# A change to a kernel

A Trainium2 kernel in raw Bass. Each change is traced through the code before it is run; then its result is given, and at the end why.

## The reference

~~~python
import numpy as np
import jax
import jax.numpy as jnp
def _softmax(x, axis=-1):
    return jax.nn.softmax(x, axis=axis)
def _gelu(x):
    return jax.nn.gelu(x, approximate=True)
def _silu(x):
    return jax.nn.silu(x)
def _sigmoid(x):
    return jax.nn.sigmoid(x)
def _layernorm(x, axis=-1, eps=1e-05):
    m = jnp.mean(x, axis=axis, keepdims=True)
    v = jnp.var(x, axis=axis, keepdims=True)
    return (x - m) / jnp.sqrt(v + eps)
def _scatter_add(tgt, idx, src, axis=0):
    return tgt.at[idx].add(src)
def _segment_sum(src, seg, n):
    return jax.ops.segment_sum(src, seg, n)
kernel_name = 'mk_prb_d1_jaxref_r4_628b53'
def setup_inputs(seed: int=0):
    np.random.seed(seed)
    _w = jnp.asarray
    def _L0_attn_setup():
        import jax, jax.numpy as jnp
        import numpy as np
        import math
        E = 512
        H = 16
        D = E // H
        def _alibi_slopes(n):
            def pow2_slopes(n):
                start = 2 ** (-2 ** (-(math.log2(n) - 3)))
                return [start * start ** i for i in range(n)]
            if math.log2(n).is_integer():
                return pow2_slopes(n)
            c = 2 ** math.floor(math.log2(n))
            return pow2_slopes(c) + _alibi_slopes(2 * c)[::2][:n - c]
        def _alibi_bias(seq_len):
            slopes = jnp.asarray(_alibi_slopes(H), dtype=jnp.float32)
            pos = jnp.arange(seq_len)
            rel = jnp.abs(pos[None, :] - pos[:, None]).astype(jnp.float32)
            return -slopes[:, None, None] * rel[None, :, :]
        key = jax.random.key(seed)
        ks = jax.random.split(key, 5)
        B, S = (2, 512)
        scale = 1.0 / math.sqrt(E)
        x = jax.random.normal(ks[0], (B, S, E), dtype=jnp.float32)
        Wq = jax.random.normal(ks[1], (E, E), dtype=jnp.float32) * scale
        Wk = jax.random.normal(ks[2], (E, E), dtype=jnp.float32) * scale
        Wv = jax.random.normal(ks[3], (E, E), dtype=jnp.float32) * scale
        Wo = jax.random.normal(ks[4], (E, E), dtype=jnp.float32) * scale
        z = jnp.zeros((E,), dtype=jnp.float32)
        return {'x': x, 'Wq': Wq, 'bq': z, 'Wk': Wk, 'bk': z, 'Wv': Wv, 'bv': z, 'Wo': Wo, 'bo': z}
    _L0_attn_in = _L0_attn_setup()
    def _L0_ffn_setup():
        import jax, jax.numpy as jnp
        import numpy as np
        TOP_K = 2
        key = jax.random.key(seed)
        k1, k2, k3, k4 = jax.random.split(key, 4)
        B, S, H, I, E = (2, 256, 512, 352, 8)
        hidden_states = jax.random.normal(k1, (B, S, H), dtype=jnp.float32)
        gate_w = jax.random.normal(k2, (E, H), dtype=jnp.float32) * (1.0 / np.sqrt(H))
        w1 = jax.random.normal(k3, (E, 2 * I, H), dtype=jnp.float32) * (1.0 / np.sqrt(H))
        w2 = jax.random.normal(k4, (E, H, I), dtype=jnp.float32) * (1.0 / np.sqrt(I))
        return {'hidden_states': hidden_states, 'gate_w': gate_w, 'w1': w1, 'w2': w2}
    _L0_ffn_in = _L0_ffn_setup()
    _d = {'L0_attn_x': _L0_attn_in['x'], 'L0_attn_Wq': _L0_attn_in['Wq'], 'L0_attn_bq': _L0_attn_in['bq'], 'L0_attn_Wk': _L0_attn_in['Wk'], 'L0_attn_bk': _L0_attn_in['bk'], 'L0_attn_Wv': _L0_attn_in['Wv'], 'L0_attn_bv': _L0_attn_in['bv'], 'L0_attn_Wo': _L0_attn_in['Wo'], 'L0_attn_bo': _L0_attn_in['bo'], 'L0_ffn_gate_w': _L0_ffn_in['gate_w'], 'L0_ffn_w1': _L0_ffn_in['w1'], 'L0_ffn_w2': _L0_ffn_in['w2']}
    _x0 = _d['L0_attn_x']
    _d['L0_attn_x'] = jax.random.normal(jax.random.fold_in(jax.random.key(seed), 1), (4, 1024, 512), dtype=_x0.dtype)
    del _x0
    return _d
def reference(L0_attn_x, L0_attn_Wq, L0_attn_bq, L0_attn_Wk, L0_attn_bk, L0_attn_Wv, L0_attn_bv, L0_attn_Wo, L0_attn_bo, L0_ffn_gate_w, L0_ffn_w1, L0_ffn_w2):
    def _L0_attn_ref(x, Wq, bq, Wk, bk, Wv, bv, Wo, bo):
        import jax, jax.numpy as jnp
        import numpy as np
        import math
        E = 512
        H = 16
        D = E // H
        def _alibi_slopes(n):
            def pow2_slopes(n):
                start = 2 ** (-2 ** (-(math.log2(n) - 3)))
                return [start * start ** i for i in range(n)]
            if math.log2(n).is_integer():
                return pow2_slopes(n)
            c = 2 ** math.floor(math.log2(n))
            return pow2_slopes(c) + _alibi_slopes(2 * c)[::2][:n - c]
        def _alibi_bias(seq_len):
            slopes = jnp.asarray(_alibi_slopes(H), dtype=jnp.float32)
            pos = jnp.arange(seq_len)
            rel = jnp.abs(pos[None, :] - pos[:, None]).astype(jnp.float32)
            return -slopes[:, None, None] * rel[None, :, :]
        B, S, _ = x.shape
        def proj(W, b):
            return (x @ W.T + b).reshape(B, S, H, D).transpose(0, 2, 1, 3)
        q = proj(Wq, bq)
        k = proj(Wk, bk)
        v = proj(Wv, bv)
        scores = jnp.einsum('bhqd,bhkd->bhqk', q, k) / math.sqrt(D)
        causal = jnp.triu(jnp.ones((S, S), dtype=bool), k=1)
        scores = jnp.where(causal[None, None], -jnp.inf, scores)
        scores = scores + _alibi_bias(S)[None]
        probs = jax.nn.softmax(scores, axis=-1)
        out = jnp.einsum('bhqk,bhkd->bhqd', probs, v)
        out = out.transpose(0, 2, 1, 3).reshape(B, S, E)
        return out @ Wo.T + bo
    def _L0_ffn_ref(hidden_states, gate_w, w1, w2):
        import jax, jax.numpy as jnp
        import numpy as np
        TOP_K = 2
        B, S, H = hidden_states.shape
        E = gate_w.shape[0]
        T = B * S
        x = hidden_states.reshape(T, H)
        logits = jnp.einsum('th,eh->te', x, gate_w)
        probs = jax.nn.softmax(logits, axis=-1)
        topw, sel = jax.lax.top_k(probs, TOP_K)
        topw = topw / jnp.sum(topw, axis=-1, keepdims=True)
        combine = jnp.zeros((T, E), dtype=x.dtype).at[jnp.arange(T)[:, None], sel].add(topw)
        gate_up = jnp.einsum('th,eoh->eto', x, w1)
        g, u = jnp.split(gate_up, 2, axis=-1)
        act = jax.nn.silu(g) * u
        expert_out = jnp.einsum('eti,ehi->eth', act, w2)
        out = jnp.einsum('eth,te->th', expert_out, combine)
        return out.reshape(B, S, H)
    x = L0_attn_x
    xn = _layernorm(x, axis=-1)
    x = x + _L0_attn_ref(xn, L0_attn_Wq, L0_attn_bq, L0_attn_Wk, L0_attn_bk, L0_attn_Wv, L0_attn_bv, L0_attn_Wo, L0_attn_bo) + _L0_ffn_ref(xn, L0_ffn_gate_w, L0_ffn_w1, L0_ffn_w2)
    return x
_drawn_inputs = setup_inputs
def setup_inputs(seed=0):
    import zlib
    import numpy as np
    out = dict(_drawn_inputs(seed))
    spreads = {'L0_attn_bq': (0.0, 0.389),
     'L0_attn_bk': (0.0, 0.8),
     'L0_attn_bv': (0.0, 0.1),
     'L0_attn_bo': (0.0, 0.1)}
    factors = {}
    for name, (base, spread) in spreads.items():
        noise = np.random.default_rng([zlib.crc32(name.encode()), seed]).standard_normal(out[name].shape)
        drawn = base * np.exp(spread * noise) if base else spread * noise
        out[name] = jnp.asarray(drawn.astype(out[name].dtype))
    for name, factor in factors.items():
        out[name] = (out[name] * factor).astype(out[name].dtype)
    return out
~~~

## The kernel

This version passes the check below. Parts that the changes do not touch are left out, as marked.

~~~python
import math
from contextlib import ExitStack
import numpy as np
import concourse.bass as bass
from concourse import mybir
P = 128
B, S, E = 4, 1024, 512
NT = B * S // P
H, D = 16, 32
NG = 4
NX, I = 8, 352
NSLOT = (2 * B * S) // P + NX - 1
IC = [128, 128, 96]
F32 = mybir.dt.float32
F16 = mybir.dt.float16
I32 = mybir.dt.int32
U32 = mybir.dt.uint32
ALU = mybir.AluOpType
ACT = mybir.ActivationFunctionType
AX = mybir.AxisListType.X
RMAX = bass.bass_isa.ReduceOp.max
XS = 1024.0
QDOWN = 2.0 ** -6
MASK = -1e30
W1N, W2N = 4 * 2 * I, 3 * E
WEND = NX * (W1N + W2N)
LAG = 4
J_ORDER = [0, 7, 1, 6, 2, 5, 3, 4]
AHEAD = 7
XDEEP = 3
ARENA = 50240
SLOPES = [2.0 ** (-0.5 * (h + 1)) for h in range(H)]
PASS = [(0, 0), (0, 1), (1, 0)]
PAIRS = [slice(0, 3, 2), slice(0, 4, 3), slice(1, 3)]
NU = 128 * B
WCHUNK = [(x, c) for x in range(NX) for c in range(4)] + [(x, 4 + c) for x in range(NX) for c in range(3)]
C_ID, C_U, C_ONE, C_REL, C_IOTA, C_SLOPE, C_ALPHA, C_TAU, C_END = 0, 128, 256, 384, 1408, 1416, 1432, 1436, 1436 + NSLOT
LW, LB, LG, MW, MB_, MG = range(6)
BND, SW, IW, SQ, IQ, SG, IG, CV, SQQ, CK, T0, CO, NQ = range(6, 19)
M1, M2, L1, L2, S1, I1, S2, I2, BA, SA, IA, NG1, GA, IY = range(20, 34)
LWC = 34
LWO, MWO, SWO, IWO = range(40, 44)
def unit(u):
    p, small = u // 8 % 4, u % 2
    return u // 128, u // 32 % 4, p if small else 7 - p, u // 2 % 4, (u // 8) % 2, (u // 32) % 2
def turn_parts(u):
    j = unit(u)[2]
    p = min(j, 7 - j)
    if u % 2:
        return [(0, p + 1, 0, 2)]
    if p == 0:
        return [(0, 4, 1, 1), (4, 8, 5, 1)]
    return [(0, p + 1, 1, 2)] + [(c, min(j + 1, c + 4), p + 1 + c, 1) for c in range(p + 1, j + 1, 4)]
def pv_work(j):
    return ([(kt, 0, 2 * kt, 2 * P) for kt in range(j + 1)]
            + [(kt, P, j + 1 + kt, P) for kt in range(j + 1, 8 - j)])
def half_place(b, half, i):
    return i % 3 if b else half * 4 + i
def half_before(b, half, i):
    if b == 0:
        return None
    if i == 3:
        return b, half, 0
    if half:
        return b, 0, 3 if i == 0 else i
    if b == 1:
        return 0, 0, i
    return b - 1, 1, 3 if i == 0 else i
def out_slot(b, i):
    return i % (6 if b == B - 1 else 2)
def slot_before(b, i):
    n = 6 if b == B - 1 else 2
    if i >= n:
        return b, i - n
    if b == 0 or i >= 2:
        return None
    return b - 1, 6 + i
class Order:
    def __init__(self):
        self.steps, self.total, self.count = [], {}, {}
        self.size = {"S": 2, "T": 2, "O": 1, "M": 2, "Y": 2}
        self.turn = dict.fromkeys(self.size, 0)
        self.bank, self.emptied, self.tenant = {}, {}, {}
    def add(self, kind, *key, sem=None, inc=1):
        self.steps.append((kind, *key))
        if inc:
            name = sem or kind
            self.total[name] = self.total.get(name, 0) + inc
            self.count[(kind, *key)] = name, self.total[name]
    def take(self, name, *key):
        i = self.turn[name] % self.size[name]
        self.turn[name] += 1
        self.bank[key] = i
        self.emptied[key] = self.tenant.get((name, i), [])
    def leave(self, name, key, *steps):
        self.tenant[(name, self.bank[key])] = list(steps)
def plan():
    o = Order()
    add = o.add
    later, held = [], [False]
    load = {"act": 0.0, "dve": 0.0}
    def lock():
        while held[0]:
            yield
        held[0] = True
    def flush():
        while later:
            later.pop(0)()
    def take_m(*key):
        if len(later) > 1:
            flush()
        o.take("M", *key)
    def lighter(n):
        m = max(load.values())
        for e in load:
            load[e] = max(load[e], m - 2.0)
        en = "act" if load["act"] <= load["dve"] else "dve"
        load[en] += 0.19 + n / (1200 if en == "act" else 960)
        return en[0]
    def ln_load(b, half):
        for i in range(4):
            add("xload", b, half, i, sem=f"x{i}{int(not b and half)}", inc=16)
    def ln_stats(b, half):
        for i in range(4):
            add("bn", b, half, i)
            load["dve"] += 0.7
            yield
        add("rsq", b, half)
        add("newton", b, half)
    def ln_tile(b, half, i):
        add("xn", b, half, i)
        add("xnh", b, half, i)
        add("xnl", b, half, i)
        load["dve"] += 0.4
        load["act"] += 0.7
    def ln_turn(b, half, i):
        add("xnd", b, half, i, sem=f"xnd{half_place(b, half, i)}", inc=16)
        key = "xtp", b, half, i
        take_m(*key)
        add(*key)
        def rest():
            en = lighter(512) if b else "a"
            add("xt", b, half, i, en, sem="xt" + en)
            o.count["xt", b, half, i] = o.count["xt", b, half, i, en]
            o.leave("M", key, ("xt", b, half, i))
        later.append(rest)
    def ln_gate(b):
        yield from lock()
        take_m("gate", b)
        for part in range(4):
            if part:
                yield
            add("gate", b, part, inc=part == 3)
        held[0] = False
        def rest():
            add("lg", b)
            o.leave("M", ("gate", b), ("lg", b))
        later.append(rest)
    def proj_qk(b, g, qk, half):
        key = "qk", b, g, qk, half
# ... lines 161 to 167 left out
        def rest():
            add("qk32", b, g, qk, half)
            o.leave("M", key, ("qk32", b, g, qk, half))
            load["act"] += 0.7
            load["dve"] += 0.4
# ... lines 173 to 177 left out
    def stack(b, g):
        for h in range(4):
            add("stack", b, g, h, sem=f"stack{(b * NG + g) % 2}{h}", inc=48)
    def proj_v(b, g, half):
        key = "v", b, g, half
# ... lines 183 to 189 left out
        def rest():
            load["dve"] += 0.7
            add("vsb", b, g, half)
            o.leave("M", key, ("vsb", b, g, half))
        later.append(rest)
    tpv = {}
    def score(u):
        o.take("S", "score", u)
        add("score", u)
        add("mx", u)
        o.leave("S", ("score", u), ("mx", u))
        load["dve"] += 0.14 + P * (unit(u)[2] + 1) / 960
    def exps(u):
        add("exp", u)
        load["act"] += 0.28 + P * (unit(u)[2] + 1) / 1200
    def turned(u):
        for i, (c0, c1, at, gap) in enumerate(turn_parts(u)):
            o.take("T", "tr", u, i)
            add("tr", u, i)
            en = lighter((c1 - c0) * P)
            add("pt", u, i, en, sem="pt" + en)
            o.count["pt", u, i] = o.count["pt", u, i, en]
            o.leave("T", ("tr", u, i), ("pt", u, i))
        if u % 8 == 7:
            add("rx", u)
            load["dve"] += 0.5
    def values(u):
        n = len(pv_work(unit(u)[2]))
        o.take("O", "pv", u)
        for i in range(n):
            add("pv", u, i, inc=i == n - 1)
            if i < 6 and i + 1 < n:
                yield
        o.count["pv", u] = o.count["pv", u, n - 1]
        add("rt", u)
        tpv[u] = True
    def scaled(u):
        tpv.pop(u)
        b, g, j = unit(u)[:3]
        add("rsb", u)
        add("a32", u)
        o.leave("O", ("pv", u), ("a32", u))
        load["act"] += 0.4
        load["dve"] += 0.4
        add("aT", u)
        ready[(b, g, j)] = ready[(b, g, 7 - j)] = now[0] + 2
    ready, now = {}, [0]
    def o_load(b, i):
        add("oload", b, i, sem=f"res{out_slot(b, i)}", inc=16)
        add("xbo", b, i)
    def proj_o(b, i):
        key = "o", b, i
# ... lines 242 to 248 left out
        def rest():
            load["dve"] += 0.7
            add("y", b, i)
            o.leave("M", key, ("y", b, i))
        later.append(rest)
    def o_store(b, i):
        add("ostore", b, i, sem=f"yd{out_slot(b, i)}", inc=16)
    n_raw = [0]
    raw_before = [None, None]
    def w_load(what, i):
        k = n_raw[0] % 2
        n_raw[0] += 1
        add("wload", what, i, sem=f"raw{k}", inc=16)
        o.bank["wload", what, i] = k
        o.emptied["wload", what, i] = raw_before[k]
        raw_before[k] = ("wmax" if what == "max" else "wsl", i)
    def w_max():
        w_load("max", 0)
        w_load("max", 1)
        for i in range(len(WCHUNK)):
            for _ in range(2):
                yield
            add("wmax", i)
            load["dve"] += 0.7
            if i + 2 < len(WCHUNK):
                w_load("max", i + 2)
# ... lines 275 to 289 left out
    def w_scales():
        add("wtop")
        add("wgmax")
        yield
        for part in range(5):
            add("wscale", part, inc=part == 4)
            if part < 4:
                yield
        yield
# ... lines 299 to 334 left out
    def win(lo):
        add("win", lo, inc=0)
        yield
# ... lines 338 to 357 left out
    def ln_all(b):
        yield from ln_steps(b)
        yield from ln_gate(b)
        yield
# ... lines 362 to 463 left out
        for first, step, reps, end, steps in jobs:
# ... lines 465 to 478 left out
    def gather(s):
        add("gather", s, sem=f"xg{s % XDEEP}", inc=16)
    def turn_x(s):
        add("mxt", s, sem=f"mxt{s % XDEEP}", inc=16)
    def up(s):
        o.take("S", "mgu", s)
        add("mgu", s)
    def gated(s):
        add("msig", s)
        add("mglu", s)
        o.leave("S", ("mgu", s), ("mglu", s))
        add("mah", s)
        add("mal", s)
    def turn_a(s):
        o.take("T", "mat", s)
        add("mat", s)
        add("mac", s)
        o.leave("T", ("mat", s), ("mac", s))
    def down(s):
        o.take("Y", "mdn", s)
        add("mdn", s)
        add("myo", s)
        o.leave("Y", ("mdn", s), ("myo", s))
        add("scatter", s, inc=16)
    add("experts", inc=0)
    for s in range(XDEEP - 1):
        gather(s)
        turn_x(s)
    for s in range(NSLOT + AHEAD):
        if s + XDEEP - 1 < NSLOT:
# ... lines 509 to 519 left out
class Once:
    def __init__(self, engine):
        self.engine, self.made = engine, {}
    def wait_ge(self, sem, value):
        if self.made.get(sem.name, 0) < value:
            self.made[sem.name] = value
            self.engine.wait_ge(sem, value)
def program(nc, T):
    ctx = ExitStack()
    with ctx:
        build(nc, ctx, T)
def build(nc, ctx, T):
    o = plan()
    def sb(name, shape, dt):
        return ctx.enter_context(nc.sbuf_tensor(name, shape, dt))
    def ps(name, shape, dt):
        return ctx.enter_context(nc.psum_tensor(name, shape, dt))
    def dram(name, shape, dt):
        return nc.dram_tensor(name, shape, dt, kind="Internal").ap()
    plain = ["csth", "bias", "w0", "w1", "w2", "w3", "w4", "cst", "bb", "tokid", "z0", "z", "zmax",
             "dstep", "pstep", "win1_0", "win1_1", "win1_2", "win2_0", "win2_1", "win2_2"]
    sems = {n: ctx.enter_context(nc.semaphore("s_" + n)) for n in [*plain, *o.total]}
    def at(*step):
        name, value = o.count[step]
        return sems[name], value
    xn_d = dram("xn_d", [(NT + 1) * P, 2 * E], F16)
    list_d = dram("list_d", [NSLOT * P, 2], I32)
    w1_d = dram("w1_d", [P, 2, NX * W1N], F16)
    w2_d = dram("w2_d", [P, 2, NX * W2N], F16)
    arena = ctx.enter_context(nc.sbuf_tensor("arena", [P, ARENA], F32))
    names = "abcd"
    def place(at_, shape, dt):
        n = 1
        for d in shape[1:]:
            n *= d
        words = n // 2 if dt == F16 else n
        v = arena[:, at_:at_ + words]
        if dt != F32:
            v = v.bitcast(dt)
        if len(shape) > 2:
            k = names[:len(shape) - 1]
            v = v.rearrange(f"p ({' '.join(k)}) -> p {' '.join(k)}", **dict(zip(k, shape[1:])))
        return v, at_ + words
    cF = sb("cF", [P, C_END], F32)
    idh = sb("idh", [P, P], F16)
# ... lines 565 to 581 left out
    tokid = sb("tokid", [P, NT + 1], I32)
    idf = cF[:, C_ID:C_ID + P]
    rel = cF[:, C_REL:C_REL + S]
    to = 0
    wqkv, to = place(to, [P, 2, 4, 3 * E], F16)
    xnT, to = place(to, [P, 2, 4, S], F16)
    EARLY1 = to
    st, to = place(to, [P, 4, S], F16)
    t32, to = place(to, [P, 1, 512], F32)
    raw, to = place(to, [P, 2, W1N // 4], F32)
    hl, to = place(to, [P, 1, 2, W1N // 4], F16)
    stk0, to = place(to, [P, 4, 2, S], F16)
    V0, to = place(to, [P, 8, P], F32)
    xh, to = place(to, [P, 3, 2 * E], F16)
    bvb, to = place(to, [P, E], F32)
    EARLY = to
    Rsb, to = place(to, [P, 2 * P], F32)
    a32, to = place(to, [P, 2, P], F32)
    stk1, to = place(to, [P, 4, 2, S], F16)
    V1, to = place(to, [P, 8, P], F32)
# ... lines 602 to 604 left out
        r, to = place(to, [P, n], F32)
        ring.append(r)
    PT, to = place(to, [P, 2, 4, 9, P], F32)
    rexp, to = place(to, [P, 2, 2 * P], F32)
    assert to > WEND
    aT, to = place(to, [P, 2, 4, S], F16)
    LATE = to
    wo, to = place(to, [P, 2, 4, E], F16)
    bob, to = place(to, [P, E], F32)
    xb, to = place(to, [P, 4, E], F32)
    res, to = place(to, [P, 2, E], F32)
    assert to <= ARENA, to
    to = WEND
    xg, to = place(to, [P, XDEEP, 2 * E], F16)
    xT, to = place(to, [P, XDEEP, 8, P], F16)
    ex, to = place(to, [P, 2, I], F32)
    ac, to = place(to, [P, 2, I], F32)
    ah, to = place(to, [P, 2, 2, I], F16)
    aTm, to = place(to, [P, AHEAD + 1, 6, P], F16)
    yo, to = place(to, [P, 2, E], F32)
    assert to <= LATE, to
    GU = [ps(f"S{i}", [P, 1024], F32) for i in range(2)]
    SBK = [GU[0], GU[1][:, 0:512]]
    TB = [ps(f"T{i}", [P, 512], F32) for i in range(2)]
    OB = ps("O", [P, 512], F32)
    MBK = [ps("M", [P, 512], F32), GU[1][:, 512:1024]]
    YB = [OB, MBK[0]]
    rawA = PT.rearrange("p a h k c -> p (a h k c)")[:, 0:8192]
    rawW = rawA[:, 0:6144].rearrange("p (c n) -> p c n", c=4)
    rawO = rawA[:, 6144:8192].rearrange("p (c n) -> p c n", c=4)
    weights = arena[:, 0:WEND].bitcast(F16)
    XH = [xh[:, k, :] for k in range(3)] + [st[:, k, :] for k in range(4)]
    XH.append(hl[:, 0, :, :].rearrange("p a n -> p (a n)")[:, 0:2 * E])
    def col(i, n=1):
        return sc[:, i:i + n]
    def x_place(b, half, i):
        return xb[:, i, :] if b or not half else ring[i // 2 * 2][:, i % 2 * E:(i % 2 + 1) * E]
    def out_place(s):
        return res[:, s, :] if s < 2 else xb[:, s - 2, :]
    def w_rows(i):
        x, c = WCHUNK[i]
        return (2 * I, P) if c < 4 else (E, IC[c - 4])
    N = NT * NX
    tmp = xb[:, :, :].rearrange("p a n -> p (a n)")
    def t3(i):
        return tmp[:, i * N:(i + 1) * N].rearrange("p (t e) -> p t e", t=NT)
    pr = t3(0)
    LOW = [0, EARLY1, EARLY, WEND]
    def pieces(lo, hi):
        out = []
        for i in range(2):
            for x in range(NX):
                for d, n, base in ((w1_d, W1N, 0), (w2_d, W2N, 2 * NX * W1N)):
                    f = base + (i * NX + x) * n
                    if lo <= f // 2 + n // 2 - 1 < hi:
                        out.append((f, n, d, i, x))
        return sorted(out, key=lambda p: p[0])
# ... lines 662 to 666 left out
    LASTV = [("pv", NU - 1), ("pv", NU - 9)]
    def sync(sp):
        on = Once(sp)
        sp.dma_start(idh[:, :], T["cH"]).then_inc(sems["csth"], 16)
        for step in o.steps:
            kind, *key = step
            if kind == "xload":
                b, half, i = key
                t = b * 8 + half * 4 + i
                if b:
                    on.wait_ge(*at("xnl", *((b, 0) if half else (b - 1, 1) if b > 1 else (0, 0)), i))
                sp.dma_start(x_place(b, half, i), T["x"][t * P:(t + 1) * P, :]).then_inc(at(*step)[0], 16)
                if (b, half, i) == (0, 1, 3):
                    sp.dma_start(bcol[:, :], T["bcol"]).then_inc(sems["bias"], 16)
                    sp.dma_start(gwf[:, :, :], T["gw"]).then_inc(sems["bias"], 16)
                    for c in range(4):
                        sp.dma_start(rawW[:, c, :], T["wqkvT"][:, c, :]).then_inc(sems[f"w{c}"], 16)
                    sp.dma_start(rawO, T["woT"]).then_inc(sems["w4"], 16)
                    sp.dma_start(cF[:, :], T["cF"]).then_inc(sems["cst"], 16)
                    on.wait_ge(sems["z0"], 1)
                    zero = rexp[:, :, :].rearrange("p a n -> p (a n)").bitcast(F16)[:, 0:256]
                    for c in range(4):
                        sp.dma_start(xn_d[NT * P:, c * 256:(c + 1) * 256], zero).then_inc(sems["z"], 16)
                        sp.dma_start(T["out"][NT * P:, c * P:(c + 1) * P], rexp[:, 0, 0:P]).then_inc(sems["z"], 16)
            elif kind == "xnd" and key[0]:
# ... lines 692 to 706 left out
            elif kind == "oload":
# ... lines 708 to 711 left out
                if s > 1:
                    on.wait_ge(*at("listr"))
                    on.wait_ge(*at("route", 16))
                sp.dma_start(out_place(s), T["x"][t * P:(t + 1) * P, :]).then_inc(at(*step)[0], 16)
            elif kind == "ostore":
                b, i = key
                t = b * 8 + J_ORDER[i]
                on.wait_ge(*at("y", b, i))
                sp.dma_start(T["out"][t * P:(t + 1) * P, :], out_place(out_slot(b, i))).then_inc(at(*step)[0], 16)
            elif kind == "wload":
                x, c = WCHUNK[key[1]]
                n, rows = w_rows(key[1])
                if o.emptied[step]:
                    on.wait_ge(*at(*o.emptied[step]))
                src = T["w1T"][x][:, c, :] if c < 4 else T["w2T"][x, (c - 4) * P:(c - 4) * P + rows, :]
                sp.dma_start(raw[0:rows, o.bank[step], 0:n], src).then_inc(at(*step)[0], 16)
            elif kind == "wstore":
                x, c = WCHUNK[key[0]]
                n = w_rows(key[0])[0]
                on.wait_ge(*at("wsl", *key))
                f = x * W1N + c * 2 * I if c < 4 else x * W2N + (c - 4) * E
                sp.dma_start((w1_d if c < 4 else w2_d)[:, :, f:f + n], hl[:, 0, :, 0:n]).then_inc(sems["wd"], 16)
            elif kind == "lists1":
                on.wait_ge(*at("lists0"))
# ... lines 736 to 741 left out
            elif kind == "win":
# ... lines 743 to 755 left out
                    on.wait_ge(*at("rt", NU - 1))
                    on.wait_ge(*at("aT", NU - 1))
                    on.wait_ge(*at("tr", NU - 1, 0))
                for f, n, d, i, x in pieces(LOW[key[0]], LOW[key[0] + 1]):
                    name = f"win{2 if f >= 2 * NX * W1N else 1}_{key[0]}"
                    sp.dma_start(weights[:, f:f + n], d[:, i, x * n:(x + 1) * n]).then_inc(sems[name], 16)
            elif kind == "mxt":
                s, = key
                on.wait_ge(*at("gather", s))
                if s >= XDEEP:
                    on.wait_ge(*at("mgu", s - XDEEP))
                sp.dma_start_transpose(xT[:, s % XDEEP, :, :], xg[:, s % XDEEP, :]).then_inc(at(*step)[0], 16)
    def tensor(pe):
        on = Once(pe)
        reg = {}
        for step in o.steps:
            kind, *key = step
            if kind == "xtp":
                on.wait_ge(*at("xnl", *key))
                on.wait_ge(sems["csth"], 16)
                for s in o.emptied[step]:
                    on.wait_ge(*at(*s))
                tz = MBK[o.bank[step]][:, :].bitcast(F16)
                k = half_place(*key)
                for c in range(8):
                    tp = pe.transpose(tz[:, c * P:(c + 1) * P], XH[k][:, c * P:(c + 1) * P], idh[:, :])
                tp.then_inc(sems["xtp"], 1)
            elif kind == "gate":
                b, part = key
# ... lines 785 to 799 left out
            elif kind == "qk":
# ... lines 801 to 813 left out
                if third == 2:
                    tp.then_inc(sems["qk"], 1)
            elif kind == "v":
                b, g, half, i = key
# ... lines 818 to 831 left out
                if i == 3:
                    tp.then_inc(sems["v"], 1)
            elif kind == "score":
                u, = key
# ... lines 836 to 856 left out
            elif kind == "pv":
# ... lines 858 to 872 left out
                if i == len(work) - 1:
                    tp.then_inc(sems["pv"], 1)
            elif kind == "rt":
                u, = key
                k = unit(u)[4]
                on.wait_ge(*at("rx", u))
                for i in range(2):
                    tp = pe.transpose(OB[:, (2 + i) * P:(3 + i) * P], rexp[:, k, i * P:(i + 1) * P], idf)
                tp.then_inc(sems["rt"], 1)
            elif kind == "o":
                b, i, third = key
# ... lines 884 to 895 left out
                if third == 2:
                    tp.then_inc(sems["o"], 1)
            elif kind == "rank":
                on.wait_ge(*at("route", 11))
# ... lines 900 to 902 left out
                A = pr.rearrange("p t e -> p (t e)")
                pe.matmul(z[:, 0:N], cF[:, C_U:C_U + P], A, start=True, stop=True)
                pe.matmul(z[:, N:2 * N], cF[:, C_ONE:C_ONE + P], A, start=True, stop=True).then_inc(sems["rank"], 1)
            elif kind == "experts":
                on.wait_ge(*at("aT", NU - 1))
                on.wait_ge(*at("route", 16))
            elif kind == "mgu":
# ... lines 910 to 916 left out
                        on.wait_ge(sems[f"win1_{k}"], n_win[1, k])
                reg[s] = pe.value_load(off[0:1, 0, s:s + 1], min_val=0, max_val=(NX - 1) * W1N)
                n = 0
                for a, w_ in PASS:
                    for c in range(4):
                        for i in range(2):
                            tp = pe.matmul(
                                y[:, i * 512:i * 512 + I], xT[:, s % XDEEP, 4 * a + c, :],
                                weights[:, bass.ds(reg[s] + (w_ * NX * W1N + c * 2 * I + i * I), I)],
                                start=(n == 0), stop=(n == 11))
                        n += 1
                tp.then_inc(sems["mgu"], 1)
            elif kind == "mat":
                s, = key
                for x in o.emptied[step]:
                    on.wait_ge(*at(*x))
                on.wait_ge(*at("mal", s))
                tz = TB[o.bank[step]][:, :].bitcast(F16)
                for c, n in enumerate(IC):
                    for i in range(2):
                        f = (2 * c + i) * P
                        tp = pe.transpose(tz[0:n, f:f + P], ah[:, s % 2, i, c * P:c * P + n], idh[:, :])
                tp.then_inc(sems["mat"], 1)
            elif kind == "mdn":
                s, = key
                v = s % (AHEAD + 1)
                z = YB[o.bank[step]]
                for x in o.emptied[step]:
                    on.wait_ge(*at(*x))
                on.wait_ge(*at("mac", s))
                for k in range(3):
                    if n_win[2, k]:
                        on.wait_ge(sems[f"win2_{k}"], n_win[2, k])
                r2 = pe.value_load(off[0:1, 1, s:s + 1], min_val=0, max_val=(NX - 1) * W2N)
                k = 0
                for a, w_ in PASS:
                    for c, n in enumerate(IC):
                        tp = pe.matmul(
                            z[:, :], aTm[0:n, v, 2 * c + a, :],
                            weights[0:n, bass.ds(r2 + (2 * NX * W1N + w_ * NX * W2N + c * E), E)],
                            start=(k == 0), stop=(k == 8))
                        k += 1
                tp.then_inc(sems["mdn"], 1)
    def vector(dve):
        on = Once(dve)
        made = [0]
        def then(ins):
            made[0] += 1
            ins.then_inc(sems["dstep"], 1)
            on.wait_ge(sems["dstep"], made[0])
        def scales(src, s, inv, least):
            a, b, c = (col(i).bitcast(I32) for i in (src, s, inv))
            low = float((127 + least) << 23)
            then(dve.tensor_scalar(c, a, 0x7F800000, None, ALU.bitwise_and))
            then(dve.tensor_scalar(c, c, low, None, ALU.max))
            then(dve.tensor_scalar(b, c, -1.0, float(268 << 23), ALU.mult, ALU.add))
            then(dve.tensor_scalar(c, c, float(14 << 23), None, ALU.subtract))
        def top(i, src):
            return dve.tensor_reduce(col(i), src, AX, ALU.max, apply_absolute_value=True)
# ... lines 976 to 983 left out
        SH, SB = [P, NT, NX], [P, NSLOT, NX]
        def bc(x, axis, shape):
            return x.unsqueeze(axis).to_broadcast(shape)
        def route(part):
            if part == 0:
                on.wait_ge(*at("lg", B - 1))
                on.wait_ge(sems["tokid"], 16)
                on.wait_ge(*at("wscale", 4))
                for half in range(2):
# ... lines 993 to 996 left out
                then(dve.tensor_reduce(mx, logits[:, :, :], AX, ALU.max))
                dve.tensor_tensor(pr, logits[:, :, :], bc(mx, 2, SH), ALU.subtract).then_inc(sems["route"], 1)
            elif part == 1:
                on.wait_ge(*at("rex"))
# ... lines 1001 to 1078 left out
        for step in o.steps:
# ... lines 1080 to 1110 left out
                on.wait_ge(sems["bias"], 32)
# ... lines 1112 to 1137 left out
                on.wait_ge(sems["cst"], 16)
# ... lines 1139 to 1152 left out
                on.wait_ge(sems["w4"], 16)
# ... lines 1154 to 1185 left out
                on.wait_ge(sems["bb"], 32)
# ... lines 1187 to 1267 left out
            elif kind == "wsl":
# ... lines 1269 to 1272 left out
                dve.scalar_tensor_tensor(hl[0:rows, 0, 1, 0:n], raw[0:rows, o.bank["wload", "split", i], 0:n], s[0:rows],
                                         hl[0:rows, 0, 0, 0:n], ALU.mult, ALU.subtract).then_inc(sems["wsl"], 1)
            elif kind == "route":
                route(key[0])
# ... lines 1277 to 1282 left out
            elif kind == "mglu":
                s, = key
                m, y = s % 2, GU[o.bank["mgu", s]]
                G, U = y[:, 0:I], y[:, 512:512 + I]
                on.wait_ge(*at("msig", s))
                then(dve.scalar_tensor_tensor(ex[:, m, :], G, col(I1), ex[:, m, :], ALU.mult, ALU.mult))
                dve.scalar_tensor_tensor(ac[:, m, :], U, col(GA), ex[:, m, :], ALU.mult,
                                         ALU.mult).then_inc(sems["mglu"], 1)
            elif kind == "mal":
                s, = key
                m = s % 2
                on.wait_ge(*at("mah", s))
                dve.tensor_tensor(ah[:, m, 1, :], ac[:, m, :], ah[:, m, 0, :], ALU.subtract).then_inc(sems["mal"], 1)
            elif kind == "mac":
                s, = key
                v = s % (AHEAD + 1)
                tz = TB[o.bank["mat", s]][:, :].bitcast(F16)
                on.wait_ge(*at("mat", s))
                if s > AHEAD:
                    on.wait_ge(*at("mdn", s - AHEAD - 1))
                dve.tensor_copy(aTm[:, v, 0:4, :].rearrange("p c n -> p (c n)"), tz[:, 0:512])
                dve.tensor_copy(aTm[0:96, v, 4:6, :].rearrange("p c n -> p (c n)"),
                                tz[0:96, 512:768]).then_inc(sems["mac"], 1)
    def scalar(act):
        on = Once(act)
        act.dma_start(bvb[:, :], T["bv"].partition_broadcast(P)).then_inc(sems["bb"], 16)
        act.dma_start(bob[:, :], T["bo"].partition_broadcast(P)).then_inc(sems["bb"], 16)
        act.dma_start(tokid[:, :], T["cI"]).then_inc(sems["tokid"], 16)
        for step in o.steps:
            kind, *key = step
            if kind == "xnh":
                b, half, i = key
                on.wait_ge(*at("xn", *key))
                if half_before(*key):
                    on.wait_ge(*at("xtp", *half_before(*key)))
                    on.wait_ge(*at("xnd", *half_before(*key)))
                act.activation(XH[half_place(*key)][:, 0:E], x_place(b, half, i), ACT.Copy).then_inc(sems["xnh"], 1)
            elif kind == "xnd" and not key[0]:
                b, half, i = key
                t = b * 8 + half * 4 + i
                on.wait_ge(*at("xnl", *key))
                act.dma_start(xn_d[t * P:(t + 1) * P, :], XH[half_place(*key)]).then_inc(at(*step)[0], 16)
            elif kind == "xt" and key[3] == "a":
                b, half, i, _ = key
# ... lines 1327 to 1331 left out
                act.activation(xnT[:, :, :, tt * P:(tt + 1) * P].rearrange("p a c n -> p (a c) n"),
                               tz.rearrange("p (c n) -> p c n", c=8), ACT.Copy).then_inc(sems["xta"], 1)
            elif kind == "wqh":
                c, = key
                on.wait_ge(sems[f"w{c}"], 16)
                on.wait_ge(*at("scales", 0))
                act.activation(wqkv[:, 0, c, :], rawW[:, c, :], ACT.Copy, scale=col(SW)).then_inc(sems["wqh"], 1)
            elif kind == "gwh":
                on.wait_ge(sems["bias"], 32)
                on.wait_ge(*at("scales", 1))
                act.activation(gwh[:, 0, :, :].rearrange("p c n -> p (c n)"), gwf[:, :, :].rearrange("p c n -> p (c n)"),
                               ACT.Copy, scale=col(SG)).then_inc(sems["gwh"], 1)
            elif kind == "woh":
                on.wait_ge(sems["w4"], 16)
                on.wait_ge(*at("scales", 2))
                act.activation(wo[:, 0, :, :].rearrange("p c n -> p (c n)"), rawA[:, 6144:8192], ACT.Copy,
# ... lines 1348 to 1368 left out
            elif kind == "pt" and key[2] == "a":
# ... lines 1370 to 1376 left out
                act.activation(PT[:, k, h, to_:to_ + gap * (c1 - c0 - 1) + 1:gap, :],
                               TB[o.bank["tr", u, i]][:, 0:n].rearrange("p (c n) -> p c n", n=P),
                               ACT.Copy).then_inc(sems["pta"], 1)
            elif kind == "rsb":
                u, = key
                on.wait_ge(*at("rt", u))
                if u >= 8:
                    on.wait_ge(*at("a32", u - 8))
                act.activation(Rsb[:, :], OB[:, 2 * P:4 * P], ACT.Copy).then_inc(sems["rsb"], 1)
            elif kind == "wsh":
                i, = key
# ... lines 1388 to 1397 left out
            elif kind == "rex":
                on.wait_ge(*at("route", 0))
                act.activation(pr, pr, ACT.Exp).then_inc(sems["rex"], 1)
            elif kind == "experts":
                on.wait_ge(*at("pv", NU - 1))
# ... lines 1403 to 1407 left out
            elif kind == "msig":
                s, = key
                m = s % 2
                on.wait_ge(*at("mgu", s))
                if s >= 2:
                    on.wait_ge(*at("mal", s - 2))
                act.activation(ex[:, m, :], GU[o.bank["mgu", s]][:, 0:I], ACT.Sigmoid,
                               scale=col(I1)).then_inc(sems["msig"], 1)
            elif kind == "mah":
                s, = key
                m = s % 2
                on.wait_ge(*at("mglu", s))
                if s >= 2:
                    on.wait_ge(*at("mat", s - 2))
                act.activation(ah[:, m, 0, :], ac[:, m, :], ACT.Copy).then_inc(sems["mah"], 1)
            elif kind == "myo":
                s, = key
                m = s % 2
                on.wait_ge(*at("mdn", s))
                if s >= 2:
                    on.wait_ge(*at("scatter", s - 2))
                act.activation(yo[:, m, :], YB[o.bank["mdn", s]][:, :], ACT.Copy,
                               scale=tl[:, s, 1:2].bitcast(F32)).then_inc(sems["myo"], 1)
    def gpsimd(pool):
        on = Once(pool)
        made = [0]
        def then(ins):
            made[0] += 1
            ins.then_inc(sems["pstep"], 1)
            on.wait_ge(sems["pstep"], made[0])
        pool.memset(rexp[:, :, :], 0.0).then_inc(sems["z0"], 1)
        for step in o.steps:
            kind, *key = step
            if kind == "newton":
# ... lines 1442 to 1444 left out
                for _ in range(3):
# ... lines 1446 to 1448 left out
                    then(pool.tensor_tensor(r, r, u, ALU.mult))
                pool.tensor_scalar(w, r, XS, None, ALU.mult).then_inc(sems["newton"], 1)
            elif kind == "xnl":
                b, half, i = key
                k = half_place(*key)
                on.wait_ge(*at("xnh", *key))
                pool.tensor_tensor(XH[k][:, E:2 * E], x_place(b, half, i), XH[k][:, 0:E],
                                   ALU.subtract).then_inc(sems["xnl"], 1)
            elif kind == "gtops":
                on.wait_ge(*at("tops"))
                pool.partition_all_reduce(col(3, 3), col(0, 3), P, RMAX).then_inc(sems["gtops"], 1)
            elif kind == "gotop":
                on.wait_ge(*at("otop"))
                pool.partition_all_reduce(col(MWO), col(LWO), P, RMAX).then_inc(sems["gotop"], 1)
            elif kind == "wgmax":
                on.wait_ge(*at("wtop"))
                pool.partition_all_reduce(col(M1, 2), col(L1, 2), P, RMAX).then_inc(sems["wgmax"], 1)
            elif kind == "qkl":
                b, g, qk, half = key
                lo, hi = half * 512, half * 512 + 512
                on.wait_ge(*at("qkh", *key))
                pool.tensor_tensor(st[:, 2 * qk + 1, lo:hi], t32[:, 0, :], st[:, 2 * qk, lo:hi],
                                   ALU.subtract).then_inc(sems["qkl"], 1)
            elif kind == "aT":
                u, = key
# ... lines 1474 to 1479 left out
                then(pool.tensor_copy(d0, a32[:, :, :]))
                pool.tensor_tensor(d1, a32[:, :, :], d0, ALU.subtract).then_inc(sems["aT"], 1)
            elif kind == "xbo":
                b, i = key
                buf = out_place(out_slot(b, i))
                on.wait_ge(*at("oload", b, i))
                on.wait_ge(sems["bb"], 32)
                pool.tensor_tensor(buf, buf, bob[:, :], ALU.add).then_inc(sems["xbo"], 1)
            elif kind == "lists0":
                on.wait_ge(sems["tokid"], 16)
                then(pool.memset(tl[:, :, :], 0))
                pool.tensor_copy(tl[:, :, 0], tokid[:, NT:NT + 1].to_broadcast([P, NSLOT])).then_inc(sems["lists0"], 1)
            elif kind == "listw":
                t, = key
# ... lines 1494 to 1496 left out
                    pool.indirect_dma_start(
                        out=list_d, out_offset=bass.IndirectOffsetOnAxis(slot[:, i, t:t + 1].bitcast(U32), 0),
                        in_=pair[:, i, t, :], in_offset=None).then_inc(sems["listw"], 16)
            elif kind == "experts":
                on.wait_ge(*at("pv", NU - 1))
                on.wait_ge(*at("rt", NU - 1))
                on.wait_ge(*at("listr"))
                on.wait_ge(sems["z"], 128)
                for b in range(B):
                    for half in range(2):
                        for i in range(4):
                            on.wait_ge(*at("xnd", b, half, i))
            elif kind == "gather":
                s, = key
                if s >= XDEEP:
                    on.wait_ge(*at("mxt", s - XDEEP))
                pool.indirect_dma_start(
                    out=xg[:, s % XDEEP, :], out_offset=None, in_=xn_d,
                    in_offset=bass.IndirectOffsetOnAxis(tl[:, s, 0:1].bitcast(U32), 0)).then_inc(at(*step)[0], 16)
            elif kind == "scatter":
                s, = key
                on.wait_ge(*at("myo", s))
                if s:
                    on.wait_ge(*at("scatter", s - 1))
                else:
# ... lines 1522 to 1529 left out
    def _(e):
        sync(e)
    @block.tensor
    def _(e):
        tensor(e)
    @block.vector
    def _(e):
        vector(e)
    @block.scalar
    def _(e):
        scalar(e)
    @block.gpsimd
    def _(e):
        gpsimd(e)
# ... lines 1544 to 1557 left out
def layout(a):
    A = np.ascontiguousarray
    def kt(w):
        n = w.shape[0]
        return A(w.T.reshape(4, P, n).transpose(1, 0, 2))
# ... lines 1563 to 1577 left out
def kernel(**inputs):
    import concourse.bacc as bacc
    from concourse.bass_utils import run_bass_kernel_spmd as run
    nc = bacc.Bacc("TRN2", target_bir_lowering=False, num_devices=1)
    arrays = {f"in_{k}": v for k, v in layout({k: np.asarray(v) for k, v in inputs.items()}).items()}
    T = {k[3:]: nc.dram_tensor(k, v.shape, mybir.dt.from_np(v.dtype), kind="ExternalInput").ap()
         for k, v in arrays.items()}
    T["out"] = nc.dram_tensor("out", [(NT + 1) * P, E], F32, kind="ExternalOutput").ap()
    program(nc, T)
    r = run(nc, [arrays], core_ids=[0])
    return np.asarray(r.results[0]["out"])[:B * S].reshape(B, S, E)
~~~

## The check

Each version is built for the chip and then run in the instruction-level simulator with its race detector on. The run must end, and the outputs must be finite and agree with the reference within bounds. A version can fail by a data race, a semaphore race, a deadlock, NaN or inf, wrong values, a read of memory that it has not written, or a refusal by the build. The simulator fills memory that was never written with NaN and refuses most reads of bytes that still belong to an earlier tile. The race detector takes semaphore waits and drains, with what follows from them, as order. Queue order serves between TensorE's matmuls and transposes, except in the row-tile case below; on another engine it does not order a compute instruction's write after an earlier compute instruction's read, whatever the distance. It also counts as data races, when nothing orders them, two engines on one PSUM bank and 32-partition quadrant, reads included; two matmuls from different row tiles of one tiling mode into one bank and quadrant; and two Pool instructions in which different Q7 cores both read or both write the same 16 partitions, the cores being counted from each operand's start partition. A wait on an engine's compute instruction covers its earlier compute instructions. Most reads of SBUF or PSUM bytes last written under another tensor's name are refused, padding included.

## Change 1, to the kernel above

~~~diff
--- before.py
+++ after.py
@@ -490,10 +490,7 @@
         add("mah", s)
         add("mal", s)
     def turn_a(s):
-        o.take("T", "mat", s)
-        add("mat", s)
-        add("mac", s)
-        o.leave("T", ("mat", s), ("mac", s))
+        add("mat", s, sem=f"mat{s % (AHEAD + 1)}", inc=16)
     def down(s):
         o.take("Y", "mdn", s)
         add("mdn", s)
@@ -619,7 +616,7 @@
     xT, to = place(to, [P, XDEEP, 8, P], F16)
     ex, to = place(to, [P, 2, I], F32)
     ac, to = place(to, [P, 2, I], F32)
-    ah, to = place(to, [P, 2, 2, I], F16)
+    ah, to = place(to, [P, 3, 2, 3 * P], F16)
     aTm, to = place(to, [P, AHEAD + 1, 6, P], F16)
     yo, to = place(to, [P, 2, E], F32)
     assert to <= LATE, to
@@ -765,6 +762,14 @@
                 if s >= XDEEP:
                     on.wait_ge(*at("mgu", s - XDEEP))
                 sp.dma_start_transpose(xT[:, s % XDEEP, :, :], xg[:, s % XDEEP, :]).then_inc(at(*step)[0], 16)
+            elif kind == "mat":
+                s, = key
+                v = s % (AHEAD + 1)
+                on.wait_ge(*at("mal", s))
+                if s > AHEAD:
+                    on.wait_ge(*at("mdn", s - AHEAD - 1))
+                sp.dma_start_transpose(aTm[:, v, :, :],
+                                       ah[:, s % 3, :, :].rearrange("p i n -> p (i n)")).then_inc(at(*step)[0], 16)
     def tensor(pe):
         on = Once(pe)
         reg = {}
@@ -926,24 +931,13 @@
                                 start=(n == 0), stop=(n == 11))
                         n += 1
                 tp.then_inc(sems["mgu"], 1)
-            elif kind == "mat":
-                s, = key
-                for x in o.emptied[step]:
-                    on.wait_ge(*at(*x))
-                on.wait_ge(*at("mal", s))
-                tz = TB[o.bank[step]][:, :].bitcast(F16)
-                for c, n in enumerate(IC):
-                    for i in range(2):
-                        f = (2 * c + i) * P
-                        tp = pe.transpose(tz[0:n, f:f + P], ah[:, s % 2, i, c * P:c * P + n], idh[:, :])
-                tp.then_inc(sems["mat"], 1)
             elif kind == "mdn":
                 s, = key
                 v = s % (AHEAD + 1)
                 z = YB[o.bank[step]]
                 for x in o.emptied[step]:
                     on.wait_ge(*at(*x))
-                on.wait_ge(*at("mac", s))
+                on.wait_ge(*at("mat", s))
                 for k in range(3):
                     if n_win[2, k]:
                         on.wait_ge(sems[f"win2_{k}"], n_win[2, k])
@@ -952,7 +946,7 @@
                 for a, w_ in PASS:
                     for c, n in enumerate(IC):
                         tp = pe.matmul(
-                            z[:, :], aTm[0:n, v, 2 * c + a, :],
+                            z[:, :], aTm[0:n, v, 3 * a + c, :],
                             weights[0:n, bass.ds(r2 + (2 * NX * W1N + w_ * NX * W2N + c * E), E)],
                             start=(k == 0), stop=(k == 8))
                         k += 1
@@ -1292,17 +1286,8 @@
                 s, = key
                 m = s % 2
                 on.wait_ge(*at("mah", s))
-                dve.tensor_tensor(ah[:, m, 1, :], ac[:, m, :], ah[:, m, 0, :], ALU.subtract).then_inc(sems["mal"], 1)
-            elif kind == "mac":
-                s, = key
-                v = s % (AHEAD + 1)
-                tz = TB[o.bank["mat", s]][:, :].bitcast(F16)
-                on.wait_ge(*at("mat", s))
-                if s > AHEAD:
-                    on.wait_ge(*at("mdn", s - AHEAD - 1))
-                dve.tensor_copy(aTm[:, v, 0:4, :].rearrange("p c n -> p (c n)"), tz[:, 0:512])
-                dve.tensor_copy(aTm[0:96, v, 4:6, :].rearrange("p c n -> p (c n)"),
-                                tz[0:96, 512:768]).then_inc(sems["mac"], 1)
+                dve.tensor_tensor(ah[:, s % 3, 1, 0:I], ac[:, m, :], ah[:, s % 3, 0, 0:I],
+                                  ALU.subtract).then_inc(sems["mal"], 1)
     def scalar(act):
         on = Once(act)
         act.dma_start(bvb[:, :], T["bv"].partition_broadcast(P)).then_inc(sems["bb"], 16)
@@ -1417,9 +1402,9 @@
                 s, = key
                 m = s % 2
                 on.wait_ge(*at("mglu", s))
-                if s >= 2:
-                    on.wait_ge(*at("mat", s - 2))
-                act.activation(ah[:, m, 0, :], ac[:, m, :], ACT.Copy).then_inc(sems["mah"], 1)
+                if s >= 3:
+                    on.wait_ge(*at("mat", s - 3))
+                act.activation(ah[:, s % 3, 0, 0:I], ac[:, m, :], ACT.Copy).then_inc(sems["mah"], 1)
             elif kind == "myo":
                 s, = key
                 m = s % 2
~~~

### Trace

1. Hunks in order.
- `turn_a`: drops the `T` bank take and leave and the step `mac`; `mat` now counts on `mat{s % 8}` (AHEAD + 1 = 8) with inc 16.
- `ah`: shape [P, 2, 2, 352] becomes [P, 3, 2, 384], F16; `aTm` and `yo` move up in `arena`.
- `sync`: new `mat`, a DMA transpose from `ah[:, s % 3]` to `aTm[:, v]`, after waits on `mal` and `mdn`.
- `tensor`: the PE transposes of `mat` into `TB` go; `mdn` waits on `mat` in place of `mac`.
- `mdn` matmul: block index `2 * c + a` becomes `3 * a + c`.
- `vector`: `mal` uses `ah[:, s % 3, ., 0:I]`; `mac` goes.
- `scalar`: `mah` writes `ah[:, s % 3, 0, 0:I]` after `mat` of s − 3.

2. Space, in 4-byte words. WEND = 8 × (2816 + 1536) = 34816. Then xg 1536, xT 1536, ex 704, ac 704: `ah` starts at 39296. It grows from 704 to 1152 words and ends at 40448; aTm 3072 ends at 43520; yo 1024 ends at 44544. LATE cannot be formed exactly, since the `ring` sizes are left out. Lower bound: wqkv 6144, xnT 4096, st 2048, t32 512, raw 1408, hl 704, stk0 4096, V0 1024, xh 1536, bvb 512 give EARLY = 22080; Rsb 256, a32 256, stk1 4096, V1 1024 give 27712; `x_place` uses `ring[0]` and `ring[2]` with 1024 words each, 29760; PT 9216, rexp 512, aT 4096 give 43584. Any further ring entries add to that; 960 words more are needed. Upper bound: LATE + 5632 ≤ 50240, so LATE ≤ 44608. The margin is at most 64 words, 256 bytes: 44544 × 4 = 178176 bytes against at most 178432. A middle ring entry exists, since index 2 is used; at 1024 words it gives LATE = 44608 exactly, and the assertion holds. Its size is unseen.

3. Block index. The source row is `(i n)`, 768 elements: hi in 0:384, lo in 384:768. The transpose gives six blocks of 128, block 3i + c holding columns c·128 onward of half i. `aTm[0:n, v, 3 * a + c, :]` with a = 0 or 1 matches. For c = 2, n = 96: partitions 0 to 95 of blocks 2 and 5 are columns 256 to 351, which are real data. Partitions 96 to 127 hold the padding and no matmul reads them.

4. Legality of the DMA. The Trainium skill, "DMA: Bandwidth & Descriptors", allows the transpose from the SP queue, with 2-byte elements, an SBUF destination, partitions a multiple of 16 and 32-byte alignment. `ah` starts at byte 157184 = 32 × 4912, slot stride 1536 bytes; `aTm` at 161792 = 32 × 5056, slot stride 1536. All are aligned. The same page warns of two transposing streams in flight; `mxt` and `mat` are both issued from SP and form one stream.

5. Semaphore values. NSLOT = 64 + 8 − 1 = 71. `mat0` reaches 16 at s = 0, 32 at s = 8, 144 at s = 64; s = 70 uses `mat6`, value 144. Can two DMAs on one semaphore be in flight? `mat` 8 waits on `mdn` 0, which waited on `mat0` ≥ 16. The increments are thus ordered behind that wait. `mah` 3 also waits for `mat0` ≥ 16; the increment of s = 8 follows `mal` 8, `mah` 8, later on the same scalar queue than that wait. No semaphore race appears.

6. Reuse of `ah`. `mah` s overwrites slot s % 3, read by `mat` s − 3 and by `mal` s − 3. It waits on `mat` s − 3, which waited on `mal` s − 3; both are covered. `mal` s writes the lo half after `mah` s and inherits that order. `ac[:, m]` is guarded as before through `msig` waiting on `mal` s − 2.

7. Reuse of `aTm`, and the removed waits. `mac` held the waits on `mat` s and `mdn` s − 8; the new `mat` carries the second, and `mdn` s waits on the DMA's full count. The PE `mat` held the `T` bank waits, and `TB` is no longer touched in this phase. First writes of `aTm` land over words 40448 to 43520, inside the old aT if step 2 holds (40512 to 44608) and the tail of rexp. They follow `mal`, `mgu`, and the PE's `experts` waits; PE reads of aT in `o` precede `mgu` in the PE queue only if the left-out plan puts them there, and a wait on `mgu` then covers them.

8. Deadlock. SP now blocks on `mal` s and `mdn` s − 8, with later `mxt` steps behind it. Each wait is acyclic if it names a step earlier in `o.steps`; `mal` s and `mdn` s − 8 were waited on from the same place in the plan by the removed `mat` and `mac`, and `mat` s − 3 is earlier than `mat` s − 2. The loop body is left out, but the order of steps is unchanged, so no cycle is added.

9. Padding of `ah`. Who writes columns 352 to 383 of each half? `mah` and `mal` write `0:I` only and no memset is added. The DMA reads all 768 elements. Are those bytes unwritten, or under another name? `ah` is a view made by `place` on the single tensor `arena`, so every earlier write there is under the name `arena`. The question is whether attention wrote them. With LATE = 44608: aT starts at 40512, rexp at 40000, PT at 30784. Padding words: slot 0 at 39472 to 39488 and 39664 to 39680; slot 1 at 39856 to 39872 and 40048 to 40064; slot 2 at 40240 to 40256 and 40432 to 40448. The last three lie in rexp, fully written by `pool.memset(rexp[:, :, :], 0.0)`. The first three lie in PT at offsets 8688, 8880, 9072, beyond `rawA` (8192): k = 1, h = 3 starts at 8064, so blocks 4, 6 and 7 of 9. `pv_work` reads blocks 0 to 8 across 2·kt, 2·kt + 1 and j + 1 + kt, so `pt` writes all nine, on 128 partitions. These bytes hold written data.

10. Those bytes read as F16 may form NaN or inf patterns, from the low halves of fp32 probabilities. They are only moved, into partitions 96 to 127 of blocks 2 and 5, which `aTm[0:n]` excludes. No arithmetic meets them. Whether the simulator rejects such patterns in a DMA, the Trainium skill does not say.

11. Ordering of the padding read. Earlier writers: `pt` by scalar and vector, `rx` into rexp. `mat` waits on `mal`, a vector instruction that covers earlier vector ones, and through `mah` earlier scalar ones. The memset is ordered through `z0`, the zero DMAs on `z`, the Pool wait for 128, `gather`, `mxt`, `mgu`. The writes of `ah` over rexp follow the same chain, with `rt` covered by `mgu` on the PE.

12. Weighing. Indices, semaphores and slot reuse close on printed lines. The riskiest new access is the DMA read of the padding columns; it is closed by `arena` being one tensor, by the rexp memset and the `pt` writes, and by `aTm[0:n, ...]` skipping those rows. The remaining risks are NaN patterns in the moved padding and the 64-word margin resting on unseen ring sizes. The forecast is a pass.

Verdict before the run: it passes the check (chance of passing: 62 in 100).

### Result

The version produced NaN or inf.

~~~text
NonfiniteError: arena has 109 nan elements, 0.11088053385416667%
~~~

## Trying a fix

Step 10 named it: the 109 NaN elements are 0.1109% of the 128 × 768 F16 elements that `mat` reads from `ah`. The padding `I:3 * P` needs finite bytes before the first `mat`; the Pool `experts` branch fits, since its waits end the old reads of PT and rexp.

~~~diff
--- before.py
+++ after.py
@@ -1492,4 +1492,5 @@
                         for i in range(4):
                             on.wait_ge(*at("xnd", b, half, i))
+                then(pool.memset(ah[:, :, :, I:3 * P], 0.0))
             elif kind == "gather":
                 s, = key
~~~

The memset zeroes all six padding runs, and `mah` and `mal` never write them again. `then` makes Pool wait for it before `gather` 0, so `mxt`, `mgu`, `msig`, `mglu`, `mah`, `mal` and `mat` follow in order. No space is added. The risk is an earlier access of those words in a left-out line, or a fault that the first NaN hid, such as a race over the old aT. Both look unlikely. Chance of passing: 86 in 100.

The patched version passed the check.

The run confirms that finite padding ends the refusal and that no other fault stood behind it; the patched version was not run on a chip. The patch keeps the whole change. The DMA still reads the padding, which now holds zeros. By the code no output depends on it, so the patch meets the check and mends no output. `then` also holds `gather` 0 behind the memset, though `mat` alone needs that order. A memset on the vector engine before its first `mal`, after `msig` 0, would serve too; no run tested it.

## Why change 1 failed

The message and the repair together give the rule: a NaN anywhere in the view that a DMA transpose reads fails the run, used later or not. Before the change `ah` was `[P, 2, 2, I]` without padding, and the PE transposes read `c * P:c * P + n`, written columns alone. By the code only the checker objects, since `aTm[0:n, ...]` leaves those rows out (chip not run).

The trace in hindsight. Step 10 reached the cause and let it go: "They are only moved ... No arithmetic meets them." It left open whether the simulator rejects such patterns, and the forecast then treated them as harmless, although the check lists "NaN or inf" as a failure of its own and does not limit it to the outputs. It never counted the odds. The DMA reads all 768 columns, and step 9 had placed slot 0's padding in fp32 `PT`; if the low halves are spread evenly, 4096 of them at 2046 NaN patterns in 65536 make about 128, so one on the first transfer was all but certain. Step 12 called the DMA read of the padding columns "closed", which is false: written bytes and rows that no matmul reads do not make the moved values finite. It then ranked the NaN patterns as a remaining risk and forecast a pass.

Step 9 is right that the memset writes the `rexp` words, but that shows only that they are written: `rx` writes `rexp` later, so those words are not known to be zero. Steps 3, 5 and 6, on block index, semaphore values and reuse of `ah`, hold. The doubt over space in step 2 was no fault: the patched version builds with the same layout.

To carry over. When a buffer is padded so that a DMA transpose can read whole 128-column blocks, check that the padding holds finite values when read in the buffer's own dtype before the first transfer; that it was written is not enough. Stale fp32 bytes viewed as F16 can contain NaN patterns, and the simulator rejects them even when no later instruction uses them.
